# Expert MLP tail: first layer computed with the hidden dimension on partitions, transposes removed, GELU and second layer pipelined in halves

A Trainium2 kernel in raw Bass, reviewed for correctness before it was run.

## The reference

~~~python
import numpy as np
import jax
import jax.numpy as jnp
def _softmax(x, axis=-1):
    return jax.nn.softmax(x, axis=axis)
def _gelu(x):
    return jax.nn.gelu(x, approximate=True)
def _silu(x):
    return jax.nn.silu(x)
def _sigmoid(x):
    return jax.nn.sigmoid(x)
def _layernorm(x, axis=-1, eps=1e-05):
    m = jnp.mean(x, axis=axis, keepdims=True)
    v = jnp.var(x, axis=axis, keepdims=True)
    return (x - m) / jnp.sqrt(v + eps)
def _scatter_add(tgt, idx, src, axis=0):
    return tgt.at[idx].add(src)
def _segment_sum(src, seg, n):
    return jax.ops.segment_sum(src, seg, n)
kernel_name = 'mk_metaformer_d1_conv_nchw128_r2_27ddea'
def setup_inputs(seed: int=0):
    np.random.seed(seed)
    _w = jnp.asarray
    def _rec_inputs():
        import jax
        import jax.numpy as jnp
        _gk = jax.random.key(seed)
        x = -7.109e-05 + 0.9999 * jax.random.normal(jax.random.fold_in(_gk, 1), (8, 64, 128, 128), jnp.float32)
        return x
    x = _rec_inputs()
    def _L0_conv_setup():
        import jax, jax.numpy as jnp
        import numpy as np
        C = 64
        GROUPS = 8
        EPS = 1e-05
        key = jax.random.key(seed)
        ks = jax.random.split(key, 7)
        x = jax.random.normal(ks[0], (8, C, 128, 128), dtype=jnp.float32)
        gn_w = jax.random.normal(ks[1], (C,), dtype=jnp.float32) * 0.02 + 1.0
        gn_b = jax.random.normal(ks[2], (C,), dtype=jnp.float32) * 0.02
        w1 = jax.random.normal(ks[3], (C, C), dtype=jnp.float32) * (1.0 / np.sqrt(C))
        b1 = jax.random.normal(ks[4], (C,), dtype=jnp.float32) * 0.02
        w2 = jax.random.normal(ks[5], (C, C), dtype=jnp.float32) * (1.0 / np.sqrt(C))
        b2 = jax.random.normal(ks[6], (C,), dtype=jnp.float32) * 0.02
        return {'x': x, 'gn_w': gn_w, 'gn_b': gn_b, 'w1': w1, 'b1': b1, 'w2': w2, 'b2': b2}
    _L0_conv_all = _L0_conv_setup()
    _L0_conv_in = {k: v for k, v in _L0_conv_all.items() if k in ('gn_w', 'gn_b', 'w1', 'b1', 'w2', 'b2')}
    del _L0_conv_all
    def _L0_ffn_setup():
        import jax, jax.numpy as jnp
        import numpy as np
        B, S, D, E, H, O, K = (256, 1024, 64, 32, 256, 64, 8)
        key = jax.random.key(seed)
        k0, k1, k2, k3 = jax.random.split(key, 4)
        x = jax.random.normal(k0, (B, S, D), dtype=jnp.float32)
        gate_w = jax.random.normal(k1, (E, D), dtype=jnp.float32) * (1.0 / np.sqrt(D))
        gate_b = jnp.zeros((E,), dtype=jnp.float32)
        weight1 = jax.random.uniform(k2, (E, D + 1, H), dtype=jnp.float32, minval=-1.0, maxval=1.0) * (1.0 / np.sqrt(D + 1))
        weight2 = jax.random.uniform(k3, (E, H + 1, O), dtype=jnp.float32, minval=-1.0, maxval=1.0) * (1.0 / np.sqrt(H + 1))
        return {'x': x, 'gate_w': gate_w, 'gate_b': gate_b, 'weight1': weight1, 'weight2': weight2}
    _L0_ffn_all = _L0_ffn_setup()
    _L0_ffn_in = {k: v for k, v in _L0_ffn_all.items() if k in ('gate_w', 'gate_b', 'weight1', 'weight2')}
    del _L0_ffn_all
    return {'x': x, 'L0_conv_gn_w': _L0_conv_in['gn_w'], 'L0_conv_gn_b': _L0_conv_in['gn_b'], 'L0_conv_w1': _L0_conv_in['w1'], 'L0_conv_b1': _L0_conv_in['b1'], 'L0_conv_w2': _L0_conv_in['w2'], 'L0_conv_b2': _L0_conv_in['b2'], 'L0_ffn_gate_w': _L0_ffn_in['gate_w'], 'L0_ffn_gate_b': _L0_ffn_in['gate_b'], 'L0_ffn_weight1': _L0_ffn_in['weight1'], 'L0_ffn_weight2': _L0_ffn_in['weight2']}
def reference(x, L0_conv_gn_w, L0_conv_gn_b, L0_conv_w1, L0_conv_b1, L0_conv_w2, L0_conv_b2, L0_ffn_gate_w, L0_ffn_gate_b, L0_ffn_weight1, L0_ffn_weight2):
    import jax
    import jax.numpy as jnp
    def _L0_conv_ref(x, gn_w, gn_b, w1, b1, w2, b2):
        import jax, jax.numpy as jnp
        import numpy as np
        C = 64
        GROUPS = 8
        EPS = 1e-05
        x_ifft = jnp.fft.ifft2(jnp.fft.fft2(x, axes=(-2, -1)), axes=(-2, -1)).real.astype(x.dtype)
        B, Ch, H, W = x_ifft.shape
        g = x_ifft.reshape(B, GROUPS, Ch // GROUPS, H, W)
        mean = g.mean(axis=(2, 3, 4), keepdims=True)
        var = g.var(axis=(2, 3, 4), keepdims=True)
        xn = ((g - mean) * jax.lax.rsqrt(var + EPS)).reshape(B, Ch, H, W)
        xn = xn * gn_w[None, :, None, None] + gn_b[None, :, None, None]
        h = jnp.einsum('oc,bchw->bohw', w1, xn) + b1[None, :, None, None]
        h = jax.nn.relu(h)
        ffn = jnp.einsum('oc,bchw->bohw', w2, h) + b2[None, :, None, None]
        return x_ifft + ffn
    def _L0_ffn_ref(x, gate_w, gate_b, weight1, weight2):
        import jax, jax.numpy as jnp
        import numpy as np
        B, S, D, E, H, O, K = (256, 1024, 64, 32, 256, 64, 8)
        Bn, Sn, Dn = x.shape
        logits = jnp.einsum('bsd,ed->bse', x, gate_w) + gate_b
        probs = jax.nn.softmax(logits, axis=1)
        vals, idx = jax.lax.top_k(probs.transpose(0, 2, 1), K)
        topv = vals.transpose(0, 2, 1)
        topi = idx.transpose(0, 2, 1)
        flat_idx = topi.reshape(Bn, K * E)
        gathered = jnp.take_along_axis(x, flat_idx[:, :, None], axis=1)
        gathered = gathered.reshape(Bn, K, E, Dn)
        pooled = jnp.einsum('bked,bke->bed', gathered, topv)
        ones = jnp.ones((E, Bn, 1), dtype=x.dtype)
        h = jnp.concatenate([pooled.transpose(1, 0, 2), ones], axis=-1)
        h = jax.nn.gelu(jnp.einsum('ebd,edh->ebh', h, weight1), approximate=False)
        h = jnp.concatenate([h, ones], axis=-1)
        out = jnp.einsum('ebh,eho->ebo', h, weight2)
        out = out.transpose(1, 0, 2)
        weighted = jnp.einsum('beo,bke->bkeo', out, topv).reshape(Bn, K * E, O)
        outputs = jnp.zeros((Bn, Sn, O), dtype=x.dtype)
        outputs = outputs.at[jnp.arange(Bn)[:, None], flat_idx].add(weighted)
        return outputs
    def _gn(v, G=32, eps=1e-05):
        B_, C_, H_, W_ = v.shape
        g = v.reshape(B_, G, C_ // G, H_, W_)
        m = jnp.mean(g, axis=(2, 3, 4), keepdims=True)
        s = jnp.var(g, axis=(2, 3, 4), keepdims=True)
        return ((g - m) / jnp.sqrt(s + eps)).reshape(v.shape)
    def _ln_c(v, eps=1e-06):
        m = jnp.mean(v, axis=1, keepdims=True)
        s = jnp.var(v, axis=1, keepdims=True)
        return (v - m) / jnp.sqrt(s + eps)
    def _ln_t(v, eps=1e-05):
        m = jnp.mean(v, axis=-1, keepdims=True)
        s = jnp.var(v, axis=-1, keepdims=True)
        return (v - m) / jnp.sqrt(s + eps)
    def _to_tokens(v):
        B_, C_, H_, W_ = v.shape
        return v.reshape(B_, C_, H_ * W_).transpose(0, 2, 1)
    def _from_tokens(t, like):
        B_, C_, H_, W_ = like.shape
        return t.transpose(0, 2, 1).reshape(B_, C_, H_, W_)
    x = x + _L0_conv_ref(_ln_c(x), L0_conv_gn_w, L0_conv_gn_b, L0_conv_w1, L0_conv_b1, L0_conv_w2, L0_conv_b2)
    t = _to_tokens(x)
    t = t + _L0_ffn_ref(_ln_t(t), L0_ffn_gate_w, L0_ffn_gate_b, L0_ffn_weight1, L0_ffn_weight2)
    x = _from_tokens(t, x)
    return x
_drawn_inputs = setup_inputs
def setup_inputs(seed=0):
    import zlib
    import numpy as np
    out = dict(_drawn_inputs(seed))
    spreads = {'L0_ffn_gate_b': (0.0, 0.8)}
    factors = {'L0_conv_gn_w': 7.238,
     'L0_conv_gn_b': 8.0,
     'L0_conv_b1': 21.524,
     'L0_conv_b2': 5.331,
     'L0_ffn_gate_w': 8.0,
     'L0_ffn_weight1': 8.0,
     'L0_ffn_weight2': 8.0}
    for name, (base, spread) in spreads.items():
        noise = np.random.default_rng([zlib.crc32(name.encode()), seed]).standard_normal(out[name].shape)
        drawn = base * np.exp(spread * noise) if base else spread * noise
        out[name] = jnp.asarray(drawn.astype(out[name].dtype))
    for name, factor in factors.items():
        out[name] = (out[name] * factor).astype(out[name].dtype)
    return out
~~~

## The kernel before

This version passed the check below.

Parts that the change does not touch are left out, as marked.

~~~python
from contextlib import ExitStack
import concourse.bass as bass
from concourse import mybir
F32 = mybir.dt.float32
F32R = mybir.dt.float32r
U32 = mybir.dt.uint32
ALU = mybir.AluOpType
ACT = mybir.ActivationFunctionType
AX = mybir.AxisListType
P = 128
C = 64
HALVES = 2
NB = 8
PIX = 128 * 128
HW = PIX // HALVES
CH = 512
SUB = 256
UN = 2 * CH
NU = HW // UN
NG = NU // 2
NE = 32
K = 8
HID = 256
EPS_C = 1e-6
EPS = 1e-5
GN_GROUP = 8
GATHERS = K * NE // P
PASSES = ((0, 6), (6, 8))
ADDS = ((0, 3), (3, 6), (6, 7), (7, 8))
SCATTERS = tuple((b, g) for b0 in (0, 3) for g in range(2) for b in range(b0, b0 + 3)) + ((6, 0), (7, 0), (6, 1), (7, 1))
PIECES = 4
PIECE = HW // 2 // PIECES
RING = 6
CAND = PIECES * K
MRG = 2 * CAND + PIECES
SQC = 3
C_JOBS = {(0, 0): 0, (0, 1): 1, (0, 2): 2, (1, 0): 3, (2, 0): 4, (2, 1): 5, (2, 2): 6, (3, 0): 7}
S_JOBS = {(4, 0): 0, (4, 1): 1, (4, 2): 2, (5, 0): 3, (5, 1): 4, (5, 2): 5, (6, 0): 6, (6, 1): 7}
L_JOBS = {(1, 1): 0, (1, 2): 1, (3, 1): 2, (3, 2): 3}
E_JOBS = {(7, 1): 0, (7, 2): 1}
M_JOB = (7, 0)
L_UNITS = (0, 1, 4, 5)
VALUES_AT = {1: 0, 2: 1, 3: 2, 4: 3}
PLACES_AT = {2: 0, 3: 1, 4: 2, 5: 3}
EXPLOG_AT = {3: 0, 4: 1, 5: 2, 6: 3}
LATE_ADDS = (6, 7)
DIAGS_AT, PAIR_AT, NORM_AT = (1, 2, 3), (2, 4, 5), (5, 6, 7)
# ... lines 48 to 72 left out
def mk_metaformer_kernel(nc, x, gn_w, gn_b, w1T, b1, w2T, b2, gateT, gate_b, e_w1, e_w2, e_b2, *outs):
    ctx = ExitStack()
    with ctx:
        def sb(name, shape, dt=F32):
            return ctx.enter_context(nc.sbuf_tensor(name, shape, dt))
        def banks(name, n=1):
            return ctx.enter_context(nc.psum_tensor(name, [P, n * CH], F32))
        def sem(name):
            return ctx.enter_context(nc.semaphore(name))
# ... lines 82 to 139 left out
        tv_all = sb("tv_all", [P, NB, GATHERS])
        tr = sb("tr", [P, 6, NB * GATHERS])
        def batches(ap):
            return ap.rearrange("p (b g c) -> p b g c", b=NB, g=GATHERS)
        rows_all = batches(sqc[:, 0:NB * GATHERS * C])
        zs = batches(sqc[:, 2 * CH:2 * CH + NB * GATHERS * C])
        ones = gsel
        ew1 = us[0][0:C + 1, :].rearrange("d (e n) -> d e n", e=NE)
        ew2 = xs[0][:, 0:NE * 2 * C].rearrange("p (e k o) -> p e k o", e=NE, k=2)
        eb2 = gbd[0:NE, :]
        eq = xs[0][:, HW // 2:HW].rearrange("p (b f i) -> p b f i", b=NB, f=GATHERS)
        late = lg[:, 2 * PIECE:4 * PIECE]
        pool_f = late[0:C + 1, 0:NE * NB + 3 * NB]
        zsq = [eq[:, 6:8].rearrange("p b f i -> p (b f i)"), late[:, CH:2 * CH]]
        diags = [eq[:, 7 - p % 2].rearrange("p f i -> p (f i)") for p in range(3)] + [late[:, 2 * CH:3 * CH]]
        hg = us[1][:, 0:4 * CH]
        ht = us[1][:, 4 * CH:5 * CH]
        eot = us[1][:, 5 * CH:7 * CH]
        zc = us[1][:, 7 * CH:9 * CH].rearrange("p (b g c) -> p b g c", b=NB, g=GATHERS)
        id2 = gcen
        eb2t = w1n[0][:, 0:NE]
        bc, cv = banks("bc", 2), banks("cv", 2)
        tl, st1, st2 = banks("tl", 2), banks("st1"), banks("st2")
        lgp, pt = tl[:, 0:CH], tl[:, CH:2 * CH]
        first_banks = [bc, cv]
        bc_of = [bc[:, 0:CH], bc[:, CH:2 * CH]]
        pc, pd = cv[:, 0:CH], cv[:, CH:2 * CH]
        gn_p = bc[:, 0:2]
        gnb_p = bc[:, 2:3]
        mrg_p = bc[:, CH:CH + 4 * MRG]
        h_banks, add_banks = (st1[:], pt, pd, pc), (lgp, st2[:])
        w_in, x_in = sem("w_in"), [sem(f"x_in{m}") for m in range(NG)]
        const_p, const_v, const_d, const_t = sem("const_p"), sem("const_v"), sem("const_d"), sem("const_t")
        sumx_done, mean_ready, mean_steps = sem("sumx_done"), sem("mean_ready"), sem("mean_steps")
        bc_filled, bc_used = sem("bc_filled"), sem("bc_used")
        sqc_done, sumsq_done = sem("sqc_done"), sem("sumsq_done")
        lnv_done, y0_ready, rstd_steps, rstd_ready = (sem(n) for n in ("lnv_done", "y0_ready", "rstd_steps", "rstd_ready"))
        usq_done, s_done = sem("usq_done"), sem("s_done")
        gn_steps, gnred_ready, gnps_done, gnv_ready = (sem(n) for n in ("gn_steps", "gnred_ready", "gnps_done", "gnv_ready"))
        gnln_done, gny_ready, gnbias_ready, w1n_ready = (sem(n) for n in ("gnln_done", "gny_ready", "gnbias_ready", "w1n_ready"))
        c_done, h_done, d_done, x1_done = (sem(n) for n in ("c_done", "h_done", "d_done", "x1_done"))
        e_done, lcopy_done, t_done, tok_done = (sem(n) for n in ("e_done", "lcopy_done", "t_done", "tok_done"))
        sqx_done, grp_done = sem("sqx_done"), sem("grp_done")
        stored = [sem(f"stored{i}") for i in range(2)]
        msq_done, var2_ready, ln2_done, y2_ready = (sem(n) for n in ("msq_done", "var2_ready", "ln2_done", "y2_ready"))
        ln2_steps, rstd2_ready = sem("ln2_steps"), sem("rstd2_ready")
        top_steps, top_ready, expl_done, cnd4_ready = (sem(n) for n in ("top_steps", "top_ready", "expl_done", "cnd4_ready"))
        mrg_steps, bias_ready, tval_done, idx_ready = (sem(n) for n in ("mrg_steps", "bias_ready", "tval_done", "idx_ready"))
        idx_out = sem("idx_out")
        rows_in = [sem("rows_in0"), sem("rows_in1")]
        scattered = [sem(f"scattered{i}") for i in range(len(outs))]
        zero_ready, ht_ready = sem("zero_ready"), sem("ht_ready")
        t2_done = sem("t2_done")
        ln_steps, rvar_ready, rln_done, ry_ready = (sem(n) for n in ("ln_steps", "rvar_ready", "rln_done", "ry_ready"))
        z_ready, pool_done, pooled_ready = (sem(n) for n in ("z_ready", "pool_done", "pooled_ready"))
        ew_in, l1_done, gelu_done, l2_done = (sem(n) for n in ("ew_in", "l1_done", "gelu_done", "l2_done"))
        eo_ready, ob_done, diag_ready = (sem(n) for n in ("eo_ready", "ob_done", "diag_ready"))
        pxr_done, eq_ready, z_done, add_done, row_ready = (
            sem(n) for n in ("pxr_done", "eq_ready", "z_done", "add_done", "row_ready"))
        pex_done, ebias_ready = sem("pex_done"), sem("ebias_ready")
        pool_steps, const_steps = sem("pool_steps"), sem("const_steps")
        x_h = x.rearrange("b c (h m n) -> b h c m n", h=HALVES, m=NG)
        out_ts = [o.rearrange("(h u p t) c -> u p h (t c)", h=HALVES, u=NU, p=P) for o in outs]
        RSTD_STEPS, GN_STEPS, LN2_STEPS, TOP_STEPS, MRG_STEPS = 4, 7, 5, 11, 11
        def unit(buf, u, ring=NU):
            j = u % ring
            return buf[:, UN * j:UN * (j + 1)]
        def half_chunk(buf, u, h, sl):
            return buf[C * h:C * h + C, UN * u + CH * sl:UN * u + CH * sl + CH]
        bc_l = bc[:].rearrange("p (sl i r) -> p i sl r", sl=2, i=2)
        def place(b, i):
            return PIECE * ((PIECES * b + i) % RING)
        def piece(b, i):
            return lg[:, place(b, i):place(b, i) + PIECE]
        def used(eng, it, kind, k):
            eng.wait_ge(bc_used, job_count(it, kind, k))
        def wait(eng, s, value):
            if value > 0:
                eng.wait_ge(s, value)
        class Steps:
            def __init__(self, eng, s, base):
                self.eng, self.sem, self.base, self.n = eng, s, base, 0
            def __call__(self, ins):
                self.n += 1
                ins.then_inc(self.sem, 1)
                self.eng.wait_ge(self.sem, self.base + self.n)
        def newton(link, v, y, a, eps):
            link(nc.vector.scalar_tensor_tensor(out=a, in0=v, scalar=eps, in1=y, op0=ALU.add, op1=ALU.mult))
            link(nc.vector.scalar_tensor_tensor(out=a, in0=a, scalar=-0.5, in1=y, op0=ALU.mult, op1=ALU.mult))
        block = ctx.enter_context(nc.Block())
        @block.sync
        def _(sp):
            def load(b, m, slot):
                for h in range(HALVES):
                    sp.dma_start(xs[slot][C * h:C * h + C, 2 * UN * m:2 * UN * (m + 1)], x_h[b, h, :, m, :]).then_inc(x_in[m], 16)
            for m in range(NG):
                load(0, m, 0)
            for vec, src in enumerate((gn_w, gn_b, b1, b2)):
                for h in range(HALVES):
                    sp.dma_start(vecs[C * h:C * h + C, vec:vec + 1], src.rearrange("(c a) -> c a", a=1)).then_inc(w_in, 16)
# ... lines 240 to 250 left out
            def load_weights(part):
                e = slice(NE // 8 * part, NE // 8 * (part + 1))
                if part == 0:
                    sp.wait_ge(grp_done, 7 * NG)
                    sp.dma_start(eb2, e_b2).then_inc(ew_in, 16)
                sp.dma_start(ew1[:, e], e_w1[:, e]).then_inc(ew_in, 16)
                sp.dma_start(ew2[:, e], e_w2[:, e]).then_inc(ew_in, 16)
            def store(b, u):
                sp.wait_ge(tok_done, NU * b + u + 1)
# ... lines 260 to 278 left out
        def _(pe):
# ... lines 280 to 287 left out
            def conv1(b, par, u):
# ... lines 289 to 291 left out
                for h, sl in ((0, 0), (1, 1), (0, 1), (1, 0)):
                    r = slice(C * h, C * h + C)
                    mm = pe.matmul(cv[C * sl:C * sl + C, CH * h:CH * h + CH], w1n[par][r, r], half_chunk(us[par], u, h, sl),
                                   start=True, stop=True)
                mm.then_inc(c_done, 1)
            def conv2(b, u):
                pe.wait_ge(h_done, NU * b + u + 1)
                for sl, h in ((0, 0), (1, 1), (0, 1), (1, 0)):
                    r = slice(C * sl, C * sl + C)
                    mm = pe.matmul(cv[C * h:C * h + C, CH * sl:CH * sl + CH], w2bd[r, r], hid[r, CH * h:CH * h + CH],
                                   start=True, stop=True)
                mm.then_inc(d_done, 1)
            def tokens(b, par, u):
                pe.wait_ge(x1_done, NU * b + u + 1)
                wait(pe, tok_done, NU * b + u)
                wait(pe, lcopy_done, NU * b + u)
                for k in range(8):
                    mm = pe.transpose(tl[:, P * k:P * k + P], unit(xs[par], u)[:, k:UN:8], ident[:])
                mm.then_inc(t_done, 1)
            def logits(b, par, u):
                pe.wait_ge(tok_done, NU * b + u + 1)
                for sl in range(2):
                    for sub in range(2):
                        for h in range(2):
                            c, col = 2 * sub + h, UN * u + CH * sl + SUB * sub
                            mm = pe.matmul(lgp[NE * c:NE * c + NE, SUB * sl:SUB * sl + SUB], gcen[:, NE * h:NE * h + NE],
                                           xs[par][:, col:col + SUB], start=True, stop=True)
                mm.then_inc(e_done, 1)
            def x1_sums(b, par, m):
                if m == 0:
# ... lines 322 to 326 left out
            def x1_square_sums(b, m):
                pe.wait_ge(sqx_done, NU * b + 2 * m + 2)
                sum_group(st2[:, SUB:2 * SUB], sqx, m, 2, False).then_inc(grp_done, 1)
            def x_sums(n, m):
                if m == 0:
# ... lines 332 to 334 left out
                if m % 2 == 1:
                    mm.then_inc(sumx_done, 1)
            def first_x_sums(m):
                pe.wait_ge(x_in[m], 32)
                wait(pe, mean_ready, m)
                sum_group(st2[:, 0:SUB], xs[0], m, NU, True).then_inc(sumx_done, 1)
            def xc_square_sums(n, m):
                pe.wait_ge(sqc_done, NU * n + 2 * m + 2)
                sum_group(st1[:, SUB:2 * SUB], sqc, m, SQC, n == 0).then_inc(sumsq_done, 1)
            def spread_at(it, at):
                if at in jobs_of(it):
                    spread_stat(it, *jobs_of(it)[at])
            def spread_stat(it, kind, k):
# ... lines 348 to 367 left out
                if kind == "M":
# ... lines 369 to 371 left out
                    pe.matmul(mrg_p, fold[:].rearrange("p g e -> p (g e)"), cnd4[:].rearrange("p r c -> p (r c)"),
                              start=True, stop=True).then_inc(bc_filled, 1)
                    return
                for i in range(2):
                    for sl in range(2):
# ... lines 377 to 383 left out
                        mm = pe.matmul(out[:, CH * sl + SUB * i:CH * sl + SUB * i + SUB], weights,
                                       stat[32 * c:32 * c + 32, :], start=True, stop=True)
                mm.then_inc(bc_filled, 1)
            def norm_sums(n):
                pe.wait_ge(gnred_ready, 2 * (n + 1))
                if n == 0:
                    pe.wait_ge(const_p, 2)
                    pe.wait_ge(w_in, 16 * 18)
                pe.matmul(gn_p, gsel[:], gs[:], start=True, stop=True).then_inc(gnps_done, 1)
            def norm_bias(n):
                pe.wait_ge(gnbias_ready, n + 1)
                pe.matmul(gnb_p, w1bd[:], gt[:, 7:8], start=True, stop=True).then_inc(gnps_done, 1)
            def step(it, s):
                par, n = it % 2, it + 1
# ... lines 398 to 441 left out
            def prologue():
# ... lines 443 to 448 left out
                pe.wait_ge(w_in, 16 * 18)
                pe.matmul(lgp[:, 0:C], cen[:], gbd[:], start=True, stop=True).then_inc(const_t, 1)
                xc_square_sums(0, NG - 1)
                for k in range(NU):
# ... lines 453 to 456 left out
                norm_bias(0)
            def pool_rows(b0, b1):
                for b in range(b0, b1):
                    for g in range(GATHERS):
                        mm = pe.matmul(pc[0:C, NE * b:NE * b + NE], zs[:, b, g, :], esel[:],
                                       start=(g == 0), stop=(g == GATHERS - 1))
                mm.then_inc(pool_done, 1)
            def spread_pixels(p):
                pe.wait_ge(diag_ready, p + 1)
                pe.wait_ge(bc_used, job_count(7, "L", 1) if p == 0 else job_count(7, "L", 3) if p < 3 else job_count(8, "M", 7))
                wait(pe, eq_ready, p - 1)
                pe.matmul(bc_of[p % 2], ones[:], diags[p], start=True, stop=True).then_inc(pxr_done, 1)
            pe.wait_ge(const_v, 1)
            prologue()
            pe.wait_ge(const_v, 3)
            for it in range(NB):
                for s in range(NU):
                    step(it, s)
            def experts_in(p):
                pe.wait_ge(z_ready, p + 1)
                if p == 0:
                    pe.wait_ge(x1_done, NU * NB)
                pool_rows(*PASSES[p])
            def experts_up(p):
                pe.wait_ge(pooled_ready, p + 1)
                if p == 0:
                    pe.wait_ge(ebias_ready, 1)
                    pe.wait_ge(tok_done, NU * NB)
                for e in range(NE):
                    grp, slot = e // 4, e % 4
                    mm = pe.matmul(h_banks[grp // 2][32 * slot:32 * slot + 32, HID * (grp % 2):HID * (grp % 2) + HID],
                                   pool_f[:, NB * e:NB * e + 32], ew1[:, e, :], start=True, stop=True, skip_group_check=True)
                    if e % 8 == 7:
                        mm.then_inc(l1_done, 1)
            def experts_turn(p):
                for i in range(4):
                    pe.wait_ge(gelu_done, 4 * p + i + 1)
                    for k in range(4):
                        mm = pe.transpose(h_banks[i][:, P * k:P * k + P], hg[:, CH * i + P * k:CH * i + P * k + P], ident[:])
                    mm.then_inc(t2_done, 1)
            def experts_down(p):
                pe.wait_ge(ht_ready, 4 * p + 4)
                for e in range(0, NE, 2):
                    for k in range(2):
                        for par in range(2):
                            col = 32 * (2 * (e // 4) + k) + NB * ((e + par) % 4)
                            mm = pe.matmul(pd[C * par:C * par + C, NB * (e // 2):NB * (e // 2) + NB], ew2[:, e + par, k, :],
                                           ht[:, col:col + NB], start=(k == 0), stop=(k == 1), skip_group_check=True)
                mm.then_inc(l2_done, 1)
            def expert_rows(p):
                b0, b1 = PASSES[p]
                pe.wait_ge(eo_ready, p + 1)
                for b in range(b0, b1):
                    mm = pe.matmul(pt[:, C * (b - b0):C * (b - b0) + C], eot[:, P * b:P * b + P], id2[:], start=True, stop=True)
                mm.then_inc(ob_done, 1)
            def add_rows(i):
                pe.wait_ge(z_done, i // 2 + 1)
                pe.wait_ge(eq_ready, 3 + i // 2)
                if i < 2:
                    pe.wait_ge(lcopy_done, NU * NB)
                else:
                    pe.wait_ge(row_ready, i - 1)
                for b in range(*ADDS[i]):
                    for g in range(GATHERS):
                        col = GATHERS * C * (b - ADDS[i][0]) + C * g
                        for f in range(GATHERS):
                            mm = pe.matmul(add_banks[i % 2][:, col:col + C], eq[:, b, f, P * g:P * g + P], zc[:, b, f, :],
                                           start=(f == 0), stop=(f == GATHERS - 1))
                mm.then_inc(add_done, 1)
            tokens(NB - 1, 1, NU - 1)
            x1_sums(NB - 1, 1, NG - 1)
            experts_in(0)
            pe.wait_ge(ew_in, 16 * 17)
            for h in range(HALVES):
                mm = pe.matmul(pd[C * h:C * h + C, 0:NE], eb2, ident[0:NE, 0:NE], start=True, stop=True)
            mm.then_inc(pex_done, 1)
            x1_square_sums(NB - 1, NG - 1)
            logits(NB - 1, 1, NU - 1)
            experts_up(0)
            for k in (2, 3):
                spread_stat(NB, "E", k)
            experts_turn(0)
            spread_stat(NB, "M", NB - 1)
            experts_down(0)
            expert_rows(0)
            add_rows(0)
            experts_in(1)
            experts_up(1)
            add_rows(1)
            spread_pixels(3)
            experts_turn(1)
            experts_down(1)
            expert_rows(1)
            for i in (2, 3):
                add_rows(i)
        @block.scalar
        def _(act):
            def rsqrt_start(v, ln, y, eps, ln_done, y_ready, count):
                nc.scalar.activation(ln, v, ACT.Ln, bias=eps).then_inc(ln_done, 1)
                act.wait_ge(ln_done, count)
                nc.scalar.activation(y, ln, ACT.Exp, scale=-0.5).then_inc(y_ready, 1)
            def token_rsqrt(part, b0, b1):
                act.wait_ge(rvar_ready, part + 1)
                n = slice(GATHERS * b0, GATHERS * b1)
                rsqrt_start(tr[:, 1, n], tr[:, 3, n], tr[:, 2, n], 0.0, rln_done, ry_ready, part + 1)
            def relu(b, par, u):
                act.wait_ge(c_done, NU * b + u + 1)
                wait(act, d_done, NU * b + u)
                if u == 0:
                    act.wait_ge(w1n_ready, 2 * (b + 1))
                nc.scalar.activation(hid[:], cv[:], ACT.Relu, bias=b1n[:, par:par + 1]).then_inc(h_done, 1)
            def token_copy(b, u):
                act.wait_ge(t_done, NU * b + u + 1)
                wait(act, stored[u % 2], 16 * ((NU * b + u) // 2))
                nc.scalar.activation(tok[u % 2][:].rearrange("p h t c -> p t h c"),
                                     tl[:].rearrange("p (t h c) -> p t h c", t=8, h=2), ACT.Copy).then_inc(tok_done, 1)
            def logits_copy(b, u):
                act.wait_ge(e_done, NU * b + u + 1)
                i = PIECES * b + u // 2
                if i >= RING:
                    act.wait_ge(expl_done, i - RING + 1)
                col = place(b, u // 2) + CH * (u % 2)
                nc.scalar.activation(lg[:, col:col + CH], lgp, ACT.Copy).then_inc(lcopy_done, 1)
            def square_x1(b, par, u):
                act.wait_ge(x1_done, NU * b + u + 1)
                wait(act, grp_done, NG * b + u // 2)
                nc.scalar.activation(unit(sqx, u, 2), unit(xs[par], u), ACT.Square).then_inc(sqx_done, 1)
            def square_at(it, at):
                if at in jobs_of(it):
                    square_stat(it, *jobs_of(it)[at])
            def square_stat(it, kind, k):
                n = it + 1
                if kind == "C":
                    used(act, it, kind, k)
                    wait(act, sumsq_done, NG * n + (k - 1) // 2 if k >= SQC else NG * n)
                    nc.scalar.activation(unit(sqc, k, SQC), unit(us[n % 2], k), ACT.Square).then_inc(sqc_done, 1)
                if kind == "S":
                    used(act, it, kind, k)
                    wait(act, usq_done, NU * n + k)
                    if k == 0:
                        wait(act, gnred_ready, 2 * n)
                        wait(act, idx_ready, it - 1)
                    nc.scalar.activation(junk[:], unit(us[n % 2], k), ACT.Square, accum_out=gsq[:, k:k + 1]).then_inc(usq_done, 1)
            def explog(t, i):
                act.wait_ge(top_ready, PIECES * t + i + 1)
                nc.scalar.activation(piece(t, i), piece(t, i), ACT.Exp, bias=nmax[:, i:i + 1],
                                     accum_out=cnd[:, 2 * CAND + i:2 * CAND + i + 1]).then_inc(expl_done, 1)
            def ln2_mean_square(f):
                act.wait_ge(grp_done, NG * (f + 1) if f < NB - 1 else NG * (NB - 1) + 2 * (f - NB + 2))
                nc.scalar.activation(ta[:], st2[:, 0:SUB], ACT.Square).then_inc(msq_done, 1)
            def ln2_rsqrt(t):
                act.wait_ge(var2_ready, t + 1)
                rsqrt_start(v2[:], ta[:], y2[:], 0.0, ln2_done, y2_ready, t + 1)
            def merge_exps(m):
                act.wait_ge(bias_ready, m + 1)
                nc.scalar.activation(tval[:], pick[:, 0:GATHERS], ACT.Exp, bias=gbm[:, 1:2]).then_inc(tval_done, 1)
                nc.scalar.activation(dexp[:], cval[:, 0:4 * CAND:K].rearrange("p (r i) -> p r i", r=4), ACT.Exp,
                                     bias=gbm[:, 1:2]).then_inc(tval_done, 1)
            def ln1_rsqrt(n):
                act.wait_ge(sumsq_done, NG * (n + 1))
                if n == 0:
                    act.wait_ge(const_v, 2)
                nc.scalar.activation(lnv[:], st1[:, SUB:2 * SUB], ACT.Ln, bias=gt[:, 10:11]).then_inc(lnv_done, 1)
                act.wait_ge(lnv_done, n + 1)
                nc.scalar.activation(y0[:], lnv[:], ACT.Exp, scale=-0.5).then_inc(y0_ready, 1)
            def norm_rsqrt(n):
                act.wait_ge(gnv_ready, n + 1)
                rsqrt_start(gt[:, 3:4], gt[:, 8:9], gt[:, 4:5], 0.0, gnln_done, gny_ready, n + 1)
            def step(it, s):
# ... lines 626 to 664 left out
                square_stat(-1, "S", k)
            norm_rsqrt(0)
            for it in range(NB):
                for s in range(NU):
                    step(it, s)
            square_x1(NB - 1, 1, NU - 1)
            token_copy(NB - 1, NU - 1)
            ln2_mean_square(NB)
            logits_copy(NB - 1, NU - 1)
            ln2_rsqrt(NB)
            merge_exps(NB - 2)
            for i in (0, 1):
                explog(7, i)
            def gelu(p):
                nc.scalar.preload_act_table_set("gelu_and_others")
                for i in range(4):
                    act.wait_ge(l1_done, 4 * p + i + 1)
                    nc.scalar.activation(hg[:, CH * i:CH * i + CH], h_banks[i], ACT.Gelu).then_inc(gelu_done, 1)
            gelu(0)
            nc.scalar.preload_act_table_set("natural_log_exp_and_others")
            for i in (2, 3):
                explog(7, i)
            merge_exps(7)
            token_rsqrt(1, 6, NB)
            gelu(1)
        @block.vector
        def _(dve):
            def use_at(it, at):
                if at in jobs_of(it):
                    use_spread(it, *jobs_of(it)[at])
            def use_spread(it, kind, k):
                n, t = it + 1, it - 1
                stat = first_banks[k % 2] if it < 0 else bc
# ... lines 698 to 710 left out
                elif kind == "C":
                    ins = nc.vector.tensor_tensor(unit(us[n % 2], k), unit(xs[n % 2], k), stat[:], ALU.subtract)
                else:
                    ins = nc.vector.tensor_tensor_reduce(unit(us[n % 2], k), unit(us[n % 2], k), stat[:], 1.0, 0.0,
                                                         ALU.mult, ALU.add, gsum[:, k:k + 1])
                ins.then_inc(bc_used, 1)
# ... lines 717 to 880 left out
            lns = Steps(dve, ln_steps, 0)
            def token_norm(part, b0, b1, stages=(0, 1, 2)):
                n0, n1 = GATHERS * b0, GATHERS * b1
                shape = [P, n1 - n0, C]
# ... lines 885 to 888 left out
                if 0 in stages:
                    dve.wait_ge(rows_in[part], 16 * GATHERS * (b1 - b0))
                    lns(nc.vector.tensor_reduce(mean, r, AX.X, ALU.add))
                    lns(nc.vector.tensor_scalar(mean, mean, 1.0 / C, None, ALU.mult))
# ... lines 893 to 931 left out
            for q in range(4):
                r = slice(32 * q, 32 * q + 32)
                lo, up = (ident[r, 32 * q + 16 * i:32 * q + 16 * (i + 1)] for i in range(2))
                nc.vector.tensor_tensor(tb[r, 0:16], lo, up, ALU.add)
                cs(nc.vector.tensor_reduce(tb[r, 16:17], up, AX.X, ALU.add))
            nc.vector.tensor_copy(spread[:].rearrange("p (r y) -> p r y", y=C), tb[:, 0:16].unsqueeze(2).broadcast_to([P, 16, C]))
            nc.vector.tensor_scalar(second[:], tb[:, 16:17], -1.0, None, ALU.mult)
            nc.vector.tensor_reduce(kmask[:], ident[:].rearrange("p (k e) -> p k e", k=4), AX.X, ALU.add)
            cs(nc.vector.tensor_reduce(esel[:], ident[:].rearrange("p (k e) -> p e k", k=4), AX.X, ALU.add))
            nc.vector.tensor_copy(fold[:], esel[:].unsqueeze(1).broadcast_to([P, 4, NE]))
            for i in range(PIECES):
# ... lines 943 to 946 left out
            cs(ins)
            nc.vector.tensor_tensor(cen[:], ident[:], cen[:], ALU.subtract).then_inc(const_v, 1)
            dve.wait_ge(const_v, 2)
            for k in range(NU):
# ... lines 951 to 953 left out
            dve.wait_ge(const_t, 1)
            nc.vector.tensor_copy(gcen[:], lgp[:, 0:C]).then_inc(const_v, 1)
            rstd(0)
            for k in range(NU):
                use_spread(-1, "S", k)
            norm_reduce(0)
            norm_variance(0)
            norm_weights(0)
            norm_bias(0)
            mean(1, 0)
            for it in range(NB):
                for s in range(NU):
                    step(it, s)
            def pooled(p):
                b0, b1 = PASSES[p]
                dve.wait_ge(pool_done, p + 1)
                if p == 0:
                    dve.wait_ge(zero_ready, 1)
                else:
                    dve.wait_ge(l1_done, 4)
                nc.vector.tensor_copy(pool_f[0:C, 0:NE * NB].rearrange("c (e b) -> c b e", b=NB)[:, b0:b1],
                                      pc[0:C, 0:NE * NB].rearrange("c (b e) -> c b e", b=NB)[:, b0:b1]).then_inc(pooled_ready, 1)
            def turned(p):
                for i in range(4):
                    dve.wait_ge(t2_done, 4 * p + i + 1)
                    nc.vector.tensor_copy(ht[:, P * i:P * i + P].rearrange("p (a b) -> p a b", b=NB),
                                          h_banks[i].rearrange("p (a r) -> p a r", r=32)[:, :, 0:NB]).then_inc(ht_ready, 1)
            def expert_outs(p):
                b0, b1 = PASSES[p]
                dve.wait_ge(l2_done, p + 1)
                for par in range(2):
                    rows, shape = slice(C * par, C * par + C), [C, b1 - b0, 4, NE // 2]
                    e2 = pd[rows, 0:NE // 2 * NB].rearrange("o (e b) -> o b e", b=NB)[:, b0:b1]
                    for k in range(4):
                        ins = nc.vector.tensor_tensor(
                            eot[rows].rearrange("o (b k e) -> o b k e", b=NB, k=4)[:, b0:b1, k, par:NE:2],
                            eb2t[rows, par:NE:2].unsqueeze(1).broadcast_to([C, b1 - b0, NE // 2]), e2, ALU.add)
                ins.then_inc(eo_ready, 1)
            def contributions(p):
                b0, b1 = PASSES[p]
                dve.wait_ge(ob_done, p + 1)
                shape = [P, b1 - b0, GATHERS, C]
                nc.vector.tensor_tensor(zc[:, b0:b1],
                                        pt[:, 0:C * (b1 - b0)].rearrange("p (b c) -> p b c", c=C).unsqueeze(2).broadcast_to(shape),
                                        tv_all[:, b0:b1].unsqueeze(3).broadcast_to(shape), ALU.mult).then_inc(z_done, 1)
            def result_rows(i):
                b0, b1 = ADDS[i]
                dve.wait_ge(add_done, i + 1)
                rv = rows_all[:, b0:b1].rearrange("p b g c -> p (b g c)")
                nc.vector.tensor_tensor(rv, rv, add_banks[i % 2][:, 0:GATHERS * C * (b1 - b0)], ALU.add).then_inc(row_ready, 1)
            pooled(0)
            dve.wait_ge(pex_done, 1)
            nc.vector.tensor_copy(eb2t, pd[:, 0:NE]).then_inc(ebias_ready, 1)
            top_values(7, 0)
            top_places(7, 0)
            ln2_variance(NB)
            top_values(7, 1)
            ln2_rstd(NB)
            top_places(7, 1)
            use_spread(NB, "E", 2)
            merge_values(NB - 2, merging.pop(NB - 2))
            use_spread(NB, "E", 3)
            for i in (2, 3):
                top_values(7, i)
                top_places(7, i)
            turned(0)
            candidates(7)
            lns(nc.vector.tensor_tensor(id2[:], ident[:, 0:C], ident[:, C:P], ALU.add))
            use_spread(NB, "M", NB - 1)
            link = merge_pixels(NB, NB - 1)
            merge_values(NB - 1, link)
            expert_outs(0)
            diagonals(3)
            contributions(0)
            token_norm(1, 6, NB)
            pooled(1)
            result_rows(0)
            result_rows(1)
            equal_pixels(3)
            turned(1)
            expert_outs(1)
            contributions(1)
            for i in (2, 3):
                result_rows(i)
        @block.gpsimd
        def _(pool):
            cp = Steps(pool, pool_steps, 0)
            cp(nc.gpsimd.memset(ident[:], 0.0))
            nc.gpsimd.affine_select(out=ident[:], in_=ident[:], compare_op=ALU.not_equal, fill=1.0, base=0,
                                    pattern=[[-1, P]], channel_multiplier=1).then_inc(const_p, 1)
            nc.gpsimd.iota(iota[:], pattern=[[CAND, 4], [1, CAND]], base=0, channel_multiplier=0, allow_small_or_imprecise_dtypes=True)
            cp(nc.gpsimd.memset(gsel[:], 1.0 / (GN_GROUP * PIX)))
            for h in range(HALVES):
                v = gsel[C * h:C * h + C, :].rearrange("p (a g i) -> p a g i", a=2, g=C // GN_GROUP)
                pat = [[0, 2], [-GN_GROUP, C // GN_GROUP], [0, GN_GROUP]]
# ... lines 1049 to 1062 left out
            def add(n, k):
# ... lines 1064 to 1066 left out
                if k in LATE_ADDS:
                    pool.wait_ge(x1_done, NU * n + 2)
                xu, su = unit(xs[n % 2], k), unit(us[n % 2], k)
                nc.gpsimd.tensor_tensor(xu, xu, su, ALU.add).then_inc(s_done, 1)
            pool.wait_ge(const_p, 2)
# ... lines 1072 to 1080 left out
            nc.gpsimd.memset(pool_f, 1.0)
            nc.gpsimd.memset(eot, 0.0).then_inc(zero_ready, 1)
            gather(6)
            gather(7)
            before = [0] * len(outs)
            for b, g in SCATTERS:
                pool.wait_ge(row_ready, 1 + [b0 <= b < b1 for b0, b1 in ADDS].index(True))
                wait(pool, scattered[b], 16 * before[b])
                nc.gpsimd.indirect_dma_start(
# ... lines 1090 to 1094 left out
def kernel(x, L0_conv_gn_w, L0_conv_gn_b, L0_conv_w1, L0_conv_b1, L0_conv_w2, L0_conv_b2,
# ... lines 1096 to 1111 left out
    for name, a in ins.items():
        a = np.ascontiguousarray(a)
        arrays[f"in_{name}"] = a
        args.append(nc.dram_tensor(f"in_{name}", a.shape, mybir.dt.from_np(a.dtype), kind="ExternalInput").ap())
    names = [f"out_rows{b}" for b in range(NB)]
    for name in names:
        args.append(nc.dram_tensor(name, (PIX, C), F32, kind="ExternalOutput").ap())
# ... lines 1119 to 1123 left out
~~~

## The change

The expert MLP's first layer now makes `ew1` the stationary operand and the pooled tokens the moving one, so each hidden block lands on the 128 partitions already in the layout the second layer needs. This removes the 16 PE transposes per pass, the DVE copies in `turned`, the `hg` staging buffer and three of the four PSUM banks. All 32 experts fit in the single bank `st1`. GELU evacuates it straight into `ht` in two halves of 16 experts, so ScalarE can start before the whole layer is done.

~~~diff
--- before.py
+++ after.py
@@ -151,9 +151,8 @@
         late = lg[:, 2 * PIECE:4 * PIECE]
         pool_f = late[0:C + 1, 0:NE * NB + 3 * NB]
         zsq = [eq[:, 6:8].rearrange("p b f i -> p (b f i)"), late[:, CH:2 * CH]]
         diags = [eq[:, 7 - p % 2].rearrange("p f i -> p (f i)") for p in range(3)] + [late[:, 2 * CH:3 * CH]]
-        hg = us[1][:, 0:4 * CH]
         ht = us[1][:, 4 * CH:5 * CH]
         eot = us[1][:, 5 * CH:7 * CH]
         zc = us[1][:, 7 * CH:9 * CH].rearrange("p (b g c) -> p b g c", b=NB, g=GATHERS)
         id2 = gcen
@@ -166,9 +165,9 @@
         pc, pd = cv[:, 0:CH], cv[:, CH:2 * CH]
         gn_p = bc[:, 0:2]
         gnb_p = bc[:, 2:3]
         mrg_p = bc[:, CH:CH + 4 * MRG]
-        h_banks, add_banks = (st1[:], pt, pd, pc), (lgp, st2[:])
+        add_banks = (lgp, st2[:])
         w_in, x_in = sem("w_in"), [sem(f"x_in{m}") for m in range(NG)]
         const_p, const_v, const_d, const_t = sem("const_p"), sem("const_v"), sem("const_d"), sem("const_t")
         sumx_done, mean_ready, mean_steps = sem("sumx_done"), sem("mean_ready"), sem("mean_steps")
         bc_filled, bc_used = sem("bc_filled"), sem("bc_used")
@@ -187,10 +186,9 @@
         mrg_steps, bias_ready, tval_done, idx_ready = (sem(n) for n in ("mrg_steps", "bias_ready", "tval_done", "idx_ready"))
         idx_out = sem("idx_out")
         rows_in = [sem("rows_in0"), sem("rows_in1")]
         scattered = [sem(f"scattered{i}") for i in range(len(outs))]
-        zero_ready, ht_ready = sem("zero_ready"), sem("ht_ready")
-        t2_done = sem("t2_done")
+        zero_ready = sem("zero_ready")
         ln_steps, rvar_ready, rln_done, ry_ready = (sem(n) for n in ("ln_steps", "rvar_ready", "rln_done", "ry_ready"))
         z_ready, pool_done, pooled_ready = (sem(n) for n in ("z_ready", "pool_done", "pooled_ready"))
         ew_in, l1_done, gelu_done, l2_done = (sem(n) for n in ("ew_in", "l1_done", "gelu_done", "l2_done"))
         eo_ready, ob_done, diag_ready = (sem(n) for n in ("eo_ready", "ob_done", "diag_ready"))
@@ -210,8 +208,10 @@
         def place(b, i):
             return PIECE * ((PIECES * b + i) % RING)
         def piece(b, i):
             return lg[:, place(b, i):place(b, i) + PIECE]
+        def place_of(e, k):
+            return NB * (2 * e + k)
         def used(eng, it, kind, k):
             eng.wait_ge(bc_used, job_count(it, kind, k))
         def wait(eng, s, value):
             if value > 0:
@@ -481,28 +481,26 @@
                 pe.wait_ge(pooled_ready, p + 1)
                 if p == 0:
                     pe.wait_ge(ebias_ready, 1)
                     pe.wait_ge(tok_done, NU * NB)
+                b0, b1 = PASSES[p]
                 for e in range(NE):
-                    grp, slot = e // 4, e % 4
-                    mm = pe.matmul(h_banks[grp // 2][32 * slot:32 * slot + 32, HID * (grp % 2):HID * (grp % 2) + HID],
-                                   pool_f[:, NB * e:NB * e + 32], ew1[:, e, :], start=True, stop=True, skip_group_check=True)
-                    if e % 8 == 7:
+                    for k in range(2):
+                        col = place_of(e, k)
+                        mm = pe.matmul(st1[:, col + b0:col + b1], ew1[:, e, P * k:P * k + P], pool_f[:, NB * e + b0:NB * e + b1],
+                                       start=True, stop=True)
+                    if e % 16 == 15:
                         mm.then_inc(l1_done, 1)
-            def experts_turn(p):
-                for i in range(4):
-                    pe.wait_ge(gelu_done, 4 * p + i + 1)
-                    for k in range(4):
-                        mm = pe.transpose(h_banks[i][:, P * k:P * k + P], hg[:, CH * i + P * k:CH * i + P * k + P], ident[:])
-                    mm.then_inc(t2_done, 1)
             def experts_down(p):
-                pe.wait_ge(ht_ready, 4 * p + 4)
+                b0, b1 = PASSES[p]
                 for e in range(0, NE, 2):
+                    if e % 16 == 0:
+                        pe.wait_ge(gelu_done, 2 * p + e // 16 + 1)
                     for k in range(2):
                         for par in range(2):
-                            col = 32 * (2 * (e // 4) + k) + NB * ((e + par) % 4)
-                            mm = pe.matmul(pd[C * par:C * par + C, NB * (e // 2):NB * (e // 2) + NB], ew2[:, e + par, k, :],
-                                           ht[:, col:col + NB], start=(k == 0), stop=(k == 1), skip_group_check=True)
+                            col, out = place_of(e + par, k), NB * (e // 2)
+                            mm = pe.matmul(pd[C * par:C * par + C, out + b0:out + b1], ew2[:, e + par, k, :],
+                                           ht[:, col + b0:col + b1], start=(k == 0), stop=(k == 1), skip_group_check=True)
                 mm.then_inc(l2_done, 1)
             def expert_rows(p):
                 b0, b1 = PASSES[p]
                 pe.wait_ge(eo_ready, p + 1)
@@ -534,18 +532,16 @@
             logits(NB - 1, 1, NU - 1)
             experts_up(0)
             for k in (2, 3):
                 spread_stat(NB, "E", k)
-            experts_turn(0)
             spread_stat(NB, "M", NB - 1)
             experts_down(0)
             expert_rows(0)
             add_rows(0)
             experts_in(1)
             experts_up(1)
             add_rows(1)
             spread_pixels(3)
-            experts_turn(1)
             experts_down(1)
             expert_rows(1)
             for i in (2, 3):
                 add_rows(i)
@@ -676,11 +672,13 @@
             for i in (0, 1):
                 explog(7, i)
             def gelu(p):
                 nc.scalar.preload_act_table_set("gelu_and_others")
-                for i in range(4):
-                    act.wait_ge(l1_done, 4 * p + i + 1)
-                    nc.scalar.activation(hg[:, CH * i:CH * i + CH], h_banks[i], ACT.Gelu).then_inc(gelu_done, 1)
+                b0, b1 = PASSES[p]
+                for i in range(2):
+                    act.wait_ge(l1_done, 2 * p + i + 1)
+                    half, h = (t[:, SUB * i:SUB * i + SUB].rearrange("p (a b) -> p a b", b=NB)[:, :, b0:b1] for t in (ht, st1))
+                    nc.scalar.activation(half, h, ACT.Gelu).then_inc(gelu_done, 1)
             gelu(0)
             nc.scalar.preload_act_table_set("natural_log_exp_and_others")
             for i in (2, 3):
                 explog(7, i)
@@ -969,16 +967,11 @@
                 dve.wait_ge(pool_done, p + 1)
                 if p == 0:
                     dve.wait_ge(zero_ready, 1)
                 else:
-                    dve.wait_ge(l1_done, 4)
+                    dve.wait_ge(l1_done, 2)
                 nc.vector.tensor_copy(pool_f[0:C, 0:NE * NB].rearrange("c (e b) -> c b e", b=NB)[:, b0:b1],
                                       pc[0:C, 0:NE * NB].rearrange("c (b e) -> c b e", b=NB)[:, b0:b1]).then_inc(pooled_ready, 1)
-            def turned(p):
-                for i in range(4):
-                    dve.wait_ge(t2_done, 4 * p + i + 1)
-                    nc.vector.tensor_copy(ht[:, P * i:P * i + P].rearrange("p (a b) -> p a b", b=NB),
-                                          h_banks[i].rearrange("p (a r) -> p a r", r=32)[:, :, 0:NB]).then_inc(ht_ready, 1)
             def expert_outs(p):
                 b0, b1 = PASSES[p]
                 dve.wait_ge(l2_done, p + 1)
                 for par in range(2):
@@ -1015,9 +1008,8 @@
             use_spread(NB, "E", 3)
             for i in (2, 3):
                 top_values(7, i)
                 top_places(7, i)
-            turned(0)
             candidates(7)
             lns(nc.vector.tensor_tensor(id2[:], ident[:, 0:C], ident[:, C:P], ALU.add))
             use_spread(NB, "M", NB - 1)
             link = merge_pixels(NB, NB - 1)
@@ -1029,9 +1021,8 @@
             pooled(1)
             result_rows(0)
             result_rows(1)
             equal_pixels(3)
-            turned(1)
             expert_outs(1)
             contributions(1)
             for i in (2, 3):
                 result_rows(i)
~~~

## The check

The check is the build for the chip, then a run in the instruction-level simulator with its race detector on. The run must end, and the outputs must be finite and agree with the reference within bounds. The ways it can end:

A. it passes
B. a data race: two accesses to the same memory (SBUF, PSUM or DRAM) that nothing orders, a PSUM bank conflict among them
C. a semaphore race: a wait that different increments can meet, or an increment or clear that is not ordered with a wait and can change what the wait sees
D. deadlock or hang: instructions wait on each other for ever, whether the build finds the cycle, the simulator stops, or the run times out
E. NaN or inf turns up in an output or on the way
F. wrong values: finite, but they differ from the reference by more than the check allows
G. a read of memory that was never written or still holds another tile's data, or an access out of bounds
H. the build refuses the kernel: no space, an operand or instruction that the hardware rules do not allow, or a check of the builder such as low-precision accumulation
I. the chip stops the program with an error

## The review, before the run

**PSUM bank `st1` (least trust).** `place_of(e, k)` is `NB * (2 * e + k)`, so expert 31 with k=1 covers columns 504 to 511. All 64 outputs therefore fill exactly one 512-column bank, on all 128 partitions.

PE raises `l1_done` at `if e % 16 == 15`, that is after e=15 and after e=31. ScalarE waits `act.wait_ge(l1_done, 2 * p + i + 1)`. For i=0 it is released after e=15 and reads columns 0 to 255.

PE has no wait between e=15 and e=16. It goes straight on to 32 more matmuls into columns 256 to 511 of the same bank and the same four quadrants. No semaphore orders the i=0 GELU against those writes. The first PE wait on `gelu_done` is in `experts_down`, after the whole of `experts_up`.

The columns are disjoint, so no byte is shared. The Trainium skill's PSUM page, however, says that a TensorE write and a ScalarE read in one bank and quadrant collide even at disjoint columns, and that PSUM must be guarded by bank.

In pass 0 ScalarE may arrive late, because `explog(7, 0)`, `explog(7, 1)` and a table load come first. In pass 1 it finishes `token_rsqrt(1, 6, NB)` before DVE's `pooled(1)` can release `experts_up(1)`, so it is probably already parked on `l1_done >= 3`. The GELU then starts while PE writes e=16 onward.

The old code raised `l1_done` every eight experts, and eight experts filled exactly one whole bank of `h_banks`. PE then moved to another bank, so the overlap was clean.

**Reuse of `st1` across passes.** `experts_up(1)` follows `experts_down(0)`, whose e=16 step waits `gelu_done >= 2`. Safe.

**`ht`.** ScalarE now writes it. Pass 0, i=1 writes columns 256 to 511 while PE reads columns 0 to 255 of SBUF, which are disjoint. `gelu(1)` waits `l1_done >= 3`, which PE raises after all of `experts_down(0)`. The earlier contents of `us[1]` are finished with through `x1_done` at `NU * NB`, `zero_ready` and `pooled_ready`, the same chain that protected `hg`.

**`pd`.** The `eb2t` copy is ordered by `ebias_ready`. `expert_outs(0)` is finished before `experts_down(1)` through `eo_ready`. Each `start=(k == 0)` follows a completed pair on the same partitions, and the two `par` groups sit in different quadrants. Safe.

**`pool_f`.** DVE overwrites its pass-1 columns after `l1_done >= 2`, which is all of pass 0. The memset to 1.0 supplies the bias row. Safe.

**Ordering lost with `turned(0)`.** DVE writes `id2`, which aliases `gcen` as read by PE's last `logits`. `use_spread(NB, "E", 2)` still waits for a PE fill issued after `logits` and `experts_up(0)`. Safe.

**Counts.** There are two `l1_done` and two `gelu_done` per pass, and the waits run 1, 2, 3, 4. No consumer of `ht_ready` or `t2_done` remains.

**Deadlock.** PE waits for the M job after `experts_up(0)`. ScalarE needs only `l1_done` to leave `gelu(0)`; `explog(7, 2)` and `explog(7, 3)`, which feed `candidates(7)`, also wait for `top_ready`, which DVE raises before `candidates(7)`. No cycle found.

**Layout.** The matmul gives hidden unit 128k+p at column 16e+8k+b. `ew2[:, e + par, k, :]` uses the same contiguous split of the hidden dimension, and the old transposes produced that split too. The GELU access patterns are [128, 32, 6] and [128, 32, 2] on both sides. Only columns b0 to b1 are read, and all of them are written.

**Build and numerics.** The contraction is 65 rows from partition 0 on both operands, everything is fp32, and the output stays within one bank. Nothing here looks refused or inaccurate.

The remaining doubt is whether the race detector judges PSUM by bank or only by byte. The old one-bank-per-GELU design suggests the author had to respect banks.

Chances: A 22, B 69, C 1, D 2, E 1, F 2, G 1, H 1, I 1.

Forecast: B

## The result

The version failed with a data race.

~~~text
PsumBankConflict: PSUM bank conflict (core 0): Activation READ(st1) and the earlier PE WRITE(st1) both use PSUM bank 6, partitions 0-31, and nothing orders them: the earlier instruction is PE instruction #3274 and engine Activation is only synchronized with PE instructions through #3265. Two engines may not access one 2048-byte PSUM bank within the same 32-partition quadrant at the same time, reads included and whether or not their bytes overlap (here partitions 0-127 on PE and 0-127 on Activation): the bank is one single-ported RAM per partition and the hardware does not arbitrate. On trn2 the NEFF runs to completion and NRT reports TRAINIUM_NC_ERROR_TYPE_PSUM_COLLISION (NRT_EXEC_COMPLETED_WITH_ERR, code 1004), a colliding read can return corrupted data and a colliding Activation or DVE write is mostly dropped; measured for every pairing of a PE write, an Activation read or write and a DVE read or write in one block, clean across quadrants and across banks. Order the two with a semaphore wait, or put them on different banks. (neuron-cc's scheduler fences such pairs, in a pass concourse does not run; Tile serializes the accesses to each PSUM bank.)
Prior Instruction I-4428 :  PE Matmult out=[dt.float32@st1_set+320:[[512, 128], [1, 6]]] in=[dt.float32@lg_set+2208:[[6144, 65], [1, 6]], dt.float32@us0_set+5120:[[8192, 65], [1, 128]]] start_tensor_calc=True stop_tensor_calc=True tile_size=(128, 128) tile_position=(0, 0) 
Current Instruction I-6088 : ACT Activation wait:S[l1_done]>=1 out=[dt.float32@us1_set+2048:[[8192, 128], [8, 32], [1, 6]]] in=[dt.float32@st1_set:[[512, 128], [8, 32], [1, 6]], 0, 1, 0] func=ActivationFunctionType.Gelu  update:S[gelu_done]++1
~~~

## The repair

A later version passed the same check. Against the failing version:

~~~diff
--- before.py
+++ after.py
@@ -160,19 +160,19 @@
         bc, cv = banks("bc", 2), banks("cv", 2)
         tl, st1, st2 = banks("tl", 2), banks("st1"), banks("st2")
         lgp, pt = tl[:, 0:CH], tl[:, CH:2 * CH]
         first_banks = [bc, cv]
         bc_of = [bc[:, 0:CH], bc[:, CH:2 * CH]]
         pc, pd = cv[:, 0:CH], cv[:, CH:2 * CH]
         gn_p = bc[:, 0:2]
         gnb_p = bc[:, 2:3]
         mrg_p = bc[:, CH:CH + 4 * MRG]
-        add_banks = (lgp, st2[:])
+        h_banks, add_banks = (st1, pc), (lgp, st2[:])
         w_in, x_in = sem("w_in"), [sem(f"x_in{m}") for m in range(NG)]
         const_p, const_v, const_d, const_t = sem("const_p"), sem("const_v"), sem("const_d"), sem("const_t")
         sumx_done, mean_ready, mean_steps = sem("sumx_done"), sem("mean_ready"), sem("mean_steps")
         bc_filled, bc_used = sem("bc_filled"), sem("bc_used")
         sqc_done, sumsq_done = sem("sqc_done"), sem("sumsq_done")
         lnv_done, y0_ready, rstd_steps, rstd_ready = (sem(n) for n in ("lnv_done", "y0_ready", "rstd_steps", "rstd_ready"))
         usq_done, s_done = sem("usq_done"), sem("s_done")
         gn_steps, gnred_ready, gnps_done, gnv_ready = (sem(n) for n in ("gn_steps", "gnred_ready", "gnps_done", "gnv_ready"))
         gnln_done, gny_ready, gnbias_ready, w1n_ready = (sem(n) for n in ("gnln_done", "gny_ready", "gnbias_ready", "w1n_ready"))
@@ -480,19 +480,19 @@
             def experts_up(p):
                 pe.wait_ge(pooled_ready, p + 1)
                 if p == 0:
                     pe.wait_ge(ebias_ready, 1)
                     pe.wait_ge(tok_done, NU * NB)
                 b0, b1 = PASSES[p]
                 for e in range(NE):
                     for k in range(2):
                         col = place_of(e, k)
-                        mm = pe.matmul(st1[:, col + b0:col + b1], ew1[:, e, P * k:P * k + P], pool_f[:, NB * e + b0:NB * e + b1],
+                        mm = pe.matmul(h_banks[e // 16][:, col % SUB + b0:col % SUB + b1], ew1[:, e, P * k:P * k + P], pool_f[:, NB * e + b0:NB * e + b1],
                                        start=True, stop=True)
                     if e % 16 == 15:
                         mm.then_inc(l1_done, 1)
             def experts_down(p):
                 b0, b1 = PASSES[p]
                 for e in range(0, NE, 2):
                     if e % 16 == 0:
                         pe.wait_ge(gelu_done, 2 * p + e // 16 + 1)
                     for k in range(2):
@@ -670,19 +670,20 @@
             ln2_rsqrt(NB)
             merge_exps(NB - 2)
             for i in (0, 1):
                 explog(7, i)
             def gelu(p):
                 nc.scalar.preload_act_table_set("gelu_and_others")
                 b0, b1 = PASSES[p]
                 for i in range(2):
                     act.wait_ge(l1_done, 2 * p + i + 1)
-                    half, h = (t[:, SUB * i:SUB * i + SUB].rearrange("p (a b) -> p a b", b=NB)[:, :, b0:b1] for t in (ht, st1))
+                    half, h = (t.rearrange("p (a b) -> p a b", b=NB)[:, :, b0:b1]
+                               for t in (ht[:, SUB * i:SUB * i + SUB], h_banks[i][:, 0:SUB]))
                     nc.scalar.activation(half, h, ACT.Gelu).then_inc(gelu_done, 1)
             gelu(0)
             nc.scalar.preload_act_table_set("natural_log_exp_and_others")
             for i in (2, 3):
                 explog(7, i)
             merge_exps(7)
             token_rsqrt(1, 6, NB)
             gelu(1)
         @block.vector
~~~

## Which parts matter

Each of these was run through the same check:

- only the part of the repair at lines 169 to 169 (from `add_banks = (lgp, st2[:])`) of the failing version: failed with a data race, as before
- the repair without its part at lines 489 to 489 (from `mm = pe.matmul(st1[:, col + b0:col + b1], ew1[:, e, P * k:P * k + P], `) of the failing version: failed with a data race, as before
- the repair without its part at lines 679 to 679 (from `half, h = (t[:, SUB * i:SUB * i + SUB].rearrange("p (a b) -> p a b", b`) of the failing version: gave wrong values ("output 0 (8, 64, 128, 128): relative error 3.871e-02 (under 2e-2 is asked for); farthest at (3, 16, 51, 25): -0.7698636054992676 for -47.55778503417969")

## Why

**The fault.** The change put the whole first layer into one PSUM bank, `st1`, and then evacuated it in two halves. `place_of(e, k)` is `NB * (2 * e + k)`, so experts 0 to 15 fill columns 0 to 255 and experts 16 to 31 fill columns 256 to 511 of that bank, on all 128 partitions.

PE raises `l1_done` at `if e % 16 == 15`, so the first increment comes after e=15. PE then goes straight on to e=16 with no wait. In `gelu`, `act.wait_ge(l1_done, 2 * p + i + 1)` lets the first GELU of a pass start reading columns 0 to 255 at that same moment. PE next waits on `gelu_done` in `experts_down`, after all of `experts_up`. So nothing orders the first GELU against the matmuls of experts 16 to 31.

**How the message comes about.** ScalarE waits for `S[l1_done]>=1` and its input is six wide, so this is pass 0, i=0. The matmul writes `st1_set+320`, six wide. Column 320 is `NB * (2 * 20 + 0)`, so it is e=20, k=0. The operands agree: `us0_set+5120` is 20 × 256, and `lg_set+2208` is the start of `late` at 2 × 1024 plus 8 × 20.

The wait covers PE up to #3265, which fits e=15, k=1. Experts 16 to 19 make eight matmuls, and e=20, k=0 is the ninth, which gives #3274. The bytes are disjoint (column 320 against 0 to 255). The bank and the quadrants are the same, and that is what the check refuses.

In the version before, `l1_done` rose every eight experts, and eight experts filled one whole entry of `h_banks`. PE had left that bank before ScalarE read it.

**The repair.** `h_banks` becomes `(st1, pc)`, and the matmul writes `h_banks[e // 16][:, col % SUB + b0:col % SUB + b1]`. Experts 16 to 31 now go to `pc`, so the first GELU reads a bank that PE has left. `experts_down` can start during the second GELU, but it writes `pd`, the other bank of `cv`.

The bank `pc` is free at that point. PE reaches `experts_up` only after `pooled_ready`, when DVE has read `pc`. The later `experts_in(1)` follows `experts_down(0)`, which waits for both GELUs of pass 0.

**Which lines matter.**
- The definition alone still races, because nothing uses it.
- Without the PE line the race stays, because both halves still go to `st1`.
- Without the ScalarE line the race is gone but the values are wrong (relative error 3.871e-02). The second GELU then reads columns 256 to 511 of `st1`, which no longer receive the hidden layer; `xc_square_sums` used those columns earlier.

So the PE line removes the conflict, the ScalarE line makes the reader follow the data, and the definition serves both. This is a cure: the two engines are on different banks while they overlap. In the version that passes, the layout of `ht`, the `l1_done` and `gelu_done` counts and the removal of `turned` stay as in the failing version.

**Not settled.** Pass 1 has the same structure, but the run stopped in pass 0. A PE wait on `gelu_done` between e=15 and e=16 would also order the pair, at the cost of the overlap (not run). It would first have to be checked for deadlock: PE would then hold back `spread_stat(NB, "E", 2)`, which DVE waits for, until ScalarE has reached `gelu(0)`, and the code that raises `bias_ready` for ScalarE is not printed.

## On a chip

Yes, if the two accesses overlap in time: the Trainium skill's PSUM page reports that a TensorE write and a ScalarE read on one bank and quadrant raise `PSUM_COLLISION` (status 1004) even at disjoint columns. It also says that the colliding reads mostly return wrong data, so the GELU could take wrong hidden values. How often they would overlap on a chip for this kernel was not run.

## The review in hindsight

The forecast was right and named the exact pair. The deciding step was to count columns against the semaphore: 64 blocks of eight fill one bank, `l1_done` rises with the bank half written, and "PE has no wait between e=15 and e=16". It then set bank and quadrant, not bytes, as the thing to guard, and checked the old code's habit of raising `l1_done` only when a whole bank was finished.

One weak point is in the timing. The review said "In pass 0 ScalarE may arrive late" and expected the overlap in pass 1. The tool reported pass 0: `S[l1_done]>=1`, six columns wide, against e=20. An argument about who arrives first was not needed; the missing wait was enough in either pass.

The remaining doubt, whether the detector "judges PSUM by bank or only by byte", is the one doubt the review named for this race, with 22 given to A. The message answers it: "whether or not their bytes overlap".

## What to carry to other kernels

When a change packs several PSUM outputs into fewer banks, or splits one bank's evacuation into parts, list for each partial read which matmuls the producer issues next and into which bank. Disjoint columns do not make it safe: a matmul and a ScalarE read on one bank and quadrant need a semaphore between them, or one of them must move to another bank or quadrant. When an output moves to another bank, move its reader in the same edit; here, moving only the writer cleared the race and left wrong values.
